# A change to a kernel

A Trainium2 kernel in Tile for eight cores. Each change is traced through the code before it is run; then its result is given, and at the end why.

## The reference

~~~python
import numpy as np
import jax
import jax.numpy as jnp
def _softmax(x, axis=-1):
    return jax.nn.softmax(x, axis=axis)
def _gelu(x):
    return jax.nn.gelu(x, approximate=True)
def _silu(x):
    return jax.nn.silu(x)
def _sigmoid(x):
    return jax.nn.sigmoid(x)
def _layernorm(x, axis=-1, eps=1e-05):
    m = jnp.mean(x, axis=axis, keepdims=True)
    v = jnp.var(x, axis=axis, keepdims=True)
    return (x - m) / jnp.sqrt(v + eps)
def _scatter_add(tgt, idx, src, axis=0):
    return tgt.at[idx].add(src)
def _segment_sum(src, seg, n):
    return jax.ops.segment_sum(src, seg, n)
kernel_name = 'mk_adaln_d1_jaxref_r8_66064e'
def setup_float32(seed: int=0):
    np.random.seed(seed)
    _w = jnp.asarray
    def _L0_attn_setup():
        import jax, jax.numpy as jnp
        import numpy as np
        H = 16
        def _split_heads(t):
            B, N, D = t.shape
            return t.reshape(B, N, H, D // H).transpose(0, 2, 1, 3)
        key = jax.random.key(0)
        ks = jax.random.split(key, 9)
        B, N, D = (4, 512, 128)
        mk = lambda k, shape: jax.random.normal(k, shape, dtype=jnp.float32) * 0.02
        return {'x': jax.random.normal(ks[0], (B, N, D), dtype=jnp.float32), 'Wq': mk(ks[1], (D, D)), 'bq': mk(ks[2], (D,)), 'Wk': mk(ks[3], (D, D)), 'bk': mk(ks[4], (D,)), 'Wv': mk(ks[5], (D, D)), 'bv': mk(ks[6], (D,)), 'Wo': mk(ks[7], (D, D)), 'bo': mk(ks[8], (D,))}
    _L0_attn_in = _L0_attn_setup()
    def _L0_ffn_setup():
        import jax, jax.numpy as jnp
        import numpy as np
        D = 128
        E = 8
        K = 2
        DF = 512
        B, S = (2, 256)
        EPS_LN = 1e-05
        EPS_TOPK = 1e-08
        def _xavier(key, shape, fan_in, fan_out, dtype=jnp.float32):
            bound = float(np.sqrt(6.0 / (fan_in + fan_out)))
            return jax.random.uniform(key, shape, dtype, -bound, bound)
        key = jax.random.key(0)
        kx, kg, k1, k2 = jax.random.split(key, 4)
        return {'x': jax.random.normal(kx, (B, S, D), jnp.float32), 'gamma': jnp.ones((D,), jnp.float32), 'beta': jnp.zeros((D,), jnp.float32), 'Wg': _xavier(kg, (E, D), D, E), 'bg': jnp.zeros((E,), jnp.float32), 'W1': _xavier(k1, (E, DF, D), D, DF), 'b1': jnp.zeros((E, DF), jnp.float32), 'W2': _xavier(k2, (E, D, DF), DF, D), 'b2': jnp.zeros((E, D), jnp.float32)}
    _L0_ffn_in = _L0_ffn_setup()
    _L0_c = _w((lambda *s: np.random.randn(*s).astype(np.float32) * 0.05)(8, 128))
    _L0_wmod = _w((lambda *s: np.random.randn(*s).astype(np.float32) * 0.05)(128, 6 * 128) * 128 ** (-0.5))
    _d = {'L0_attn_x': _L0_attn_in['x'], 'L0_attn_Wq': _L0_attn_in['Wq'], 'L0_attn_bq': _L0_attn_in['bq'], 'L0_attn_Wk': _L0_attn_in['Wk'], 'L0_attn_bk': _L0_attn_in['bk'], 'L0_attn_Wv': _L0_attn_in['Wv'], 'L0_attn_bv': _L0_attn_in['bv'], 'L0_attn_Wo': _L0_attn_in['Wo'], 'L0_attn_bo': _L0_attn_in['bo'], 'L0_ffn_gamma': _L0_ffn_in['gamma'], 'L0_ffn_beta': _L0_ffn_in['beta'], 'L0_ffn_Wg': _L0_ffn_in['Wg'], 'L0_ffn_bg': _L0_ffn_in['bg'], 'L0_ffn_W1': _L0_ffn_in['W1'], 'L0_ffn_b1': _L0_ffn_in['b1'], 'L0_ffn_W2': _L0_ffn_in['W2'], 'L0_ffn_b2': _L0_ffn_in['b2'], 'L0_c': _L0_c, 'L0_wmod': _L0_wmod}
    _x0 = _d['L0_attn_x']
    _d['L0_attn_x'] = jax.random.normal(jax.random.fold_in(jax.random.key(0), 1), (8, 512, 128), dtype=_x0.dtype)
    del _x0
    return _d
def reference_float32(L0_attn_x, L0_attn_Wq, L0_attn_bq, L0_attn_Wk, L0_attn_bk, L0_attn_Wv, L0_attn_bv, L0_attn_Wo, L0_attn_bo, L0_ffn_gamma, L0_ffn_beta, L0_ffn_Wg, L0_ffn_bg, L0_ffn_W1, L0_ffn_b1, L0_ffn_W2, L0_ffn_b2, L0_c, L0_wmod):
    def _L0_attn_ref(x, Wq, bq, Wk, bk, Wv, bv, Wo, bo):
        import jax, jax.numpy as jnp
        import numpy as np
        H = 16
        def _split_heads(t):
            B, N, D = t.shape
            return t.reshape(B, N, H, D // H).transpose(0, 2, 1, 3)
        B, N, D = x.shape
        d_head = D // H
        s = (d_head ** 0.5) ** (-0.25)
        q = _split_heads(x @ Wq + bq)
        _ = x @ Wk + bk
        v = _split_heads(x @ Wv + bv)
        q = jax.nn.softmax(q, axis=-1) * s
        k = jax.nn.softmax(q, axis=-2) * s
        ctx = jnp.einsum('bhnd,bhne->bhde', k, v)
        attn = jnp.einsum('bhnd,bhde->bhne', q, ctx)
        attn = attn.transpose(0, 2, 1, 3).reshape(B, N, D)
        return attn @ Wo + bo
    def _L0_ffn_ref(x, gamma, beta, Wg, bg, W1, b1, W2, b2):
        import jax, jax.numpy as jnp
        import numpy as np
        D = 128
        E = 8
        K = 2
        DF = 512
        B, S = (2, 256)
        EPS_LN = 1e-05
        EPS_TOPK = 1e-08
        def _xavier(key, shape, fan_in, fan_out, dtype=jnp.float32):
            bound = float(np.sqrt(6.0 / (fan_in + fan_out)))
            return jax.random.uniform(key, shape, dtype, -bound, bound)
        b, s, d = x.shape
        mu = jnp.mean(x, axis=-1, keepdims=True)
        var = jnp.mean((x - mu) ** 2, axis=-1, keepdims=True)
        xn = (x - mu) / jnp.sqrt(var + EPS_LN) * gamma + beta
        xf = xn.reshape(-1, d)
        logits = xf @ Wg.T + bg
        probs = jax.nn.softmax(logits, axis=-1)
        tp, ti = jax.lax.top_k(probs, K)
        tp = tp / (jnp.sum(tp, axis=-1, keepdims=True) + EPS_TOPK)
        w = jnp.sum(jax.nn.one_hot(ti, E, dtype=xf.dtype) * tp[..., None], axis=1)
        h = jax.nn.gelu(jnp.einsum('td,efd->tef', xf, W1) + b1, approximate=False)
        y = jnp.einsum('tef,edf->ted', h, W2) + b2
        out = jnp.einsum('ted,te->td', y, w)
        return x + out.reshape(b, s, d)
    x = L0_attn_x
    mod = (_silu(L0_c) @ L0_wmod).reshape(L0_c.shape[0], 6, 1, -1)
    sa, ca, ga, sb, cb, gb = (mod[:, 0], mod[:, 1], mod[:, 2], mod[:, 3], mod[:, 4], mod[:, 5])
    ga = (2 * (ga >= 0) - 1) * jnp.maximum(jnp.abs(ga), 0.25)
    gb = (2 * (gb >= 0) - 1) * jnp.maximum(jnp.abs(gb), 0.25)
    h = _layernorm(x, axis=-1) * (1 + ca) + sa
    x = x + ga * _L0_attn_ref(h, L0_attn_Wq, L0_attn_bq, L0_attn_Wk, L0_attn_bk, L0_attn_Wv, L0_attn_bv, L0_attn_Wo, L0_attn_bo)
    h = _layernorm(x, axis=-1) * (1 + cb) + sb
    x = x + gb * _L0_ffn_ref(h, L0_ffn_gamma, L0_ffn_beta, L0_ffn_Wg, L0_ffn_bg, L0_ffn_W1, L0_ffn_b1, L0_ffn_W2, L0_ffn_b2)
    return x
_drawn_inputs = setup_float32
def setup_float32(seed=0):
    import zlib
    import numpy as np
    out = dict(_drawn_inputs(seed))
    spreads = {'L0_ffn_gamma': (1.0, 0.2),
     'L0_ffn_beta': (0.0, 0.307),
     'L0_ffn_bg': (0.0, 0.529),
     'L0_ffn_b1': (0.0, 0.526),
     'L0_ffn_b2': (0.0, 0.432)}
    factors = {'L0_attn_Wq': 8.0,
     'L0_attn_bq': 8.0,
     'L0_attn_Wv': 8.0,
     'L0_attn_bv': 8.0,
     'L0_attn_Wo': 8.0,
     'L0_attn_bo': 8.0}
    for name, (base, spread) in spreads.items():
        noise = np.random.default_rng([zlib.crc32(name.encode()), seed]).standard_normal(out[name].shape)
        drawn = base * np.exp(spread * noise) if base else spread * noise
        out[name] = jnp.asarray(drawn.astype(out[name].dtype))
    for name, factor in factors.items():
        out[name] = (out[name] * factor).astype(out[name].dtype)
    return out
def setup_inputs():
    return {k: jnp.asarray(v).astype(jnp.bfloat16) for k, v in setup_float32(0).items()}
def reference(**inputs):
    out = reference_float32(**{k: v.astype(jnp.float32) for k, v in inputs.items()})
    return jax.tree.map(lambda v: v.astype(jnp.bfloat16), out)
~~~

## The kernel

This version passes the check below.

~~~python
import contextlib
from concourse import mybir
F32 = mybir.dt.float32
BF = mybir.dt.bfloat16
ALU = mybir.AluOpType
ACT = mybir.ActivationFunctionType
AX = mybir.AxisListType
ET = mybir.EngineType
def input_shard_spec():
    ax = ("core_a", "core_b", "hbm")
    return {"L0_attn_x": (ax, None, None), "L0_c": (ax, None)}
def kernel(tc, ins, outs):
    nc = tc.nc
    with contextlib.ExitStack() as ctx:
        ctx.enter_context(tc.manual_schedule(engines={ET.Activation, ET.PE, ET.DVE, ET.Pool, ET.SP}))
        _body(tc, nc, ins, outs[0], ctx)
def _body(tc, nc, ins, out, ctx):
    V, S, G, T, SP = nc.vector, nc.scalar, nc.gpsimd, nc.tensor, nc.sync
    P, J, D, H, E, DF = 128, 4, 128, 16, 8, 512
    s = float((8 ** 0.5) ** (-0.25))
    cp = ctx.enter_context(tc.tile_pool(name="const", bufs=1))
    wp = ctx.enter_context(tc.tile_pool(name="work", bufs=1))
    gp = ctx.enter_context(tc.tile_pool(name="gel", bufs=7))
    ph = ctx.enter_context(tc.psum_pool(name="ph", bufs=3))
    pt = ctx.enter_context(tc.psum_pool(name="pt", bufs=2))
    py = ctx.enter_context(tc.psum_pool(name="py", bufs=3))
    def c(shape, dt, name):
        return cp.tile(shape, dt, name=name)
    def w_(shape, dt, name):
        return wp.tile(shape, dt, name=name)
    S.preload_act_table_set("natural_log_exp_and_others")
    x = c([P, J, D], BF, "x")
    SP.dma_start(out=x[:], in_=ins["L0_attn_x"][0].rearrange("(p j) d -> p j d", p=P))
    ccol = c([P, 1], BF, "ccol")
    gam = c([P, 2], BF, "gam")
    wmod = c([P, 6, D], BF, "wmod")
    wqv = c([P, 2, D], BF, "wqv")
    b1 = c([1, E * DF], BF, "b1")
    with nc.allow_non_contiguous_dma(reason="128 element columns"):
        S.dma_start(out=ccol[:], in_=ins["L0_c"].rearrange("o d -> d o"))
        S.dma_start(out=wmod[:], in_=ins["L0_wmod"].rearrange("d (k f) -> d k f", k=6))
        SP.dma_start(out=wqv[:, 0, :], in_=ins["L0_attn_Wq"][:, :])
        SP.dma_start(out=wqv[:, 1, :], in_=ins["L0_attn_Wv"][:, :])
        SP.dma_start(out=gam[:, 0:1], in_=ins["L0_ffn_gamma"].rearrange("(d o) -> d o", o=1))
        SP.dma_start(out=gam[:, 1:2], in_=ins["L0_ffn_beta"].rearrange("(d o) -> d o", o=1))
        SP.dma_start(out=b1[:], in_=ins["L0_ffn_b1"].rearrange("(o e) f -> o (e f)", o=1))
    w1t = c([P, 1, E * DF], BF, "w1t")
    SP.dma_start_transpose(out=w1t[:], in_=ins["L0_ffn_W1"].rearrange("e f d -> (e f) d"))
    wo = c([P, D], BF, "wo")
    SP.dma_start(out=wo[:], in_=ins["L0_attn_Wo"][:, :])
    bo = c([1, D], BF, "bo")
    SP.dma_start(out=bo[:], in_=ins["L0_attn_bo"][None, :])
    wg = c([E, D], BF, "wg")
    SP.dma_start(out=wg[:], in_=ins["L0_ffn_Wg"][:, :])
    bg = c([1, E], BF, "bg")
    SP.dma_start(out=bg[:], in_=ins["L0_ffn_bg"][None, :])
    b2 = c([E, D], BF, "b2")
    SP.dma_start(out=b2[:], in_=ins["L0_ffn_b2"][:, :])
    w2t = c([P, 4, E * D], BF, "w2t")
    SP.dma_start_transpose(out=w2t[:], in_=ins["L0_ffn_W2"].rearrange("e d f -> (e d) f"))
    bqv = c([P, 2, D], BF, "bqv")
    G.memset(bqv[:], 0.0)
    G.dma_start(out=bqv[0:1, 0, :], in_=ins["L0_attn_bq"][None, :])
    G.dma_start(out=bqv[0:1, 1, :], in_=ins["L0_attn_bv"][None, :])
    ident = c([P, P], BF, "ident")
    G.memset(ident[:], 0.0)
    G.affine_select(out=ident[:], in_=ident[:], compare_op=ALU.not_equal, fill=1.0, base=0,
                    pattern=[[-1, P]], channel_multiplier=1)
    drop = c([P, P], BF, "drop")
    G.affine_select(out=drop[:], in_=ident[:], compare_op=ALU.not_equal, fill=-1.0, base=-127,
                    pattern=[[0, P]], channel_multiplier=1)
    mask = c([P, H, 8], BF, "mask")
    G.memset(mask[:], s * s)
    G.affine_select(out=mask[:], in_=mask[:], compare_op=ALU.is_ge, fill=0.0, base=0,
                    pattern=[[-8, H], [0, 8]], channel_multiplier=1)
    G.affine_select(out=mask[:], in_=mask[:], compare_op=ALU.is_ge, fill=0.0, base=7,
                    pattern=[[8, H], [0, 8]], channel_multiplier=-1)
    half = c([P, 64], F32, "half")
    G.memset(half[:], -0.5)
    ones = c([P, P], BF, "ones")
    V.memset(ones[:], 1.0)
    negs = c([P, P], BF, "negs")
    V.memset(negs[:], -1.0)
    epst = c([P, 1], F32, "epst")
    V.memset(epst[:], 1e-5)
    elast = c([1, P], BF, "elast")
    V.memset(elast[:], 0.0)
    V.memset(elast[:, P - 1:P], 1.0)
    xn3 = w_([P, J, D], BF, "xn3")
    V.memset(xn3[:, :, D - 1:D], 1.0)
    def warm(n):
        dps = py.tile([P, 4, P], F32, name="dps", tag="y")
        for _ in range(n):
            T.matmul(dps[:], lhsT=ones[:], rhs=ones[:].unsqueeze(1).to_broadcast([P, 4, P]), start=True, stop=True)
    def rstd_act(var_ap, n, name):
        ln = w_([P, n], F32, name + "ln")
        S.activation(out=ln[:], in_=var_ap, func=ACT.Ln, bias=epst[:])
        r = w_([P, n], F32, name + "rs")
        S.activation(out=r[:], in_=ln[:], func=ACT.Exp, scale=-0.5)
        return r
    def rstd_of(var_ap, n, name):
        r = w_([P, n], F32, name + "rs")
        G.tensor_scalar_add(r[:], var_ap, 1e-5)
        G.tensor_tensor(out=r[:], in0=r[:], in1=half[:, 0:n], op=ALU.pow)
        return r
    st1 = w_([P, J, 6], F32, "st1")
    mv1 = w_([P, J, 2], F32, "mv1")
    xn1 = w_([P, J, D], BF, "xn1")
    h1t = w_([P, J, P], BF, "h1t")
    en = w_([P, 1], F32, "en")
    S.activation(out=en[:], in_=ccol[:], func=ACT.Exp, scale=-1.0)
    V.bn_stats(out=st1[:, 0, :], in_=x[:, 0, :])
    V.bn_stats(out=st1[:, 1, :], in_=x[:, 1, :])
    V.tensor_scalar_add(en[:], en[:], 1.0)
    V.bn_aggr(out=mv1[:, 0, :], in_=st1[:, 0, :])
    V.bn_aggr(out=mv1[:, 1, :], in_=st1[:, 1, :])
    V.reciprocal(en[:], en[:])
    V.bn_stats(out=st1[:, 2, :], in_=x[:, 2, :])
    sil = w_([P, 1], F32, "sil")
    V.tensor_tensor(out=sil[:], in0=en[:], in1=ccol[:], op=ALU.mult)
    V.bn_stats(out=st1[:, 3, :], in_=x[:, 3, :])
    shl = w_([P, 2], BF, "shl")
    V.tensor_copy(out=shl[:, 0:1], in_=sil[:])
    V.bn_aggr(out=mv1[:, 2, :], in_=st1[:, 2, :])
    V.bn_aggr(out=mv1[:, 3, :], in_=st1[:, 3, :])
    V.tensor_tensor(out=shl[:, 1:2], in0=sil[:], in1=shl[:, 0:1], op=ALU.subtract)
    r1 = [rstd_act(mv1[:, 2 * h:2 * h + 2, 1], 2, "l1%d" % h) for h in range(2)]
    warm(8)
    mcol_ps = pt.tile([P, 2], F32, name="mcol_ps", tag="t")
    for k in range(2):
        for i in range(2):
            T.matmul(mcol_ps[:, k:k + 1], lhsT=wmod[:, k, :], rhs=shl[:, i:i + 1], start=(i == 0), stop=(i == 1))
    def ln1(hf):
        h1_ps = pt.tile([P, 2, P], BF, name="h1_ps", tag="t")
        for i, j in enumerate((2 * hf, 2 * hf + 1)):
            V.tensor_scalar(out=xn1[:, j, :], in0=x[:, j, :], scalar1=mv1[:, j, 0:1], scalar2=r1[hf][:, i:i + 1],
                            op0=ALU.subtract, op1=ALU.mult)
            T.transpose(h1_ps[:, i, :], xn1[:, j, :], ident[:])
        return h1_ps
    h1a = ln1(0)
    mcol = w_([P, 2], F32, "mcol")
    V.tensor_copy(out=mcol[:, 0:1], in_=mcol_ps[:, 0:1])
    V.tensor_scalar_add(mcol[:, 1:2], mcol_ps[:, 1:2], 1.0)
    h1b = ln1(1)
    V.tensor_scalar(out=h1t[:, 0:2, :], in0=h1a[:], scalar1=mcol[:, 1:2], scalar2=mcol[:, 0:1],
                    op0=ALU.mult, op1=ALU.add)
    S.activation(out=h1t[:, 2:4, :], in_=h1b[:], func=ACT.Identity, scale=mcol[:, 1:2], bias=mcol[:, 0:1])
    q_ps = []
    for hf in range(2):
        qp = ph.tile([P, 2, 2, D], F32, name="qp", tag="h")
        q_ps.append(qp)
        T.matmul(qp[:], lhsT=ones[:], rhs=bqv[:].unsqueeze(1).to_broadcast([P, 2, 2, D]), start=True, stop=False)
    for hf in range(2):
        for i in range(2):
            T.matmul(q_ps[hf][:, i], lhsT=h1t[:, 2 * hf + i, :], rhs=wqv[:], start=False, stop=(i == 1))
    sbc = w_([P, 2, P], BF, "sbc")
    for i in range(2):
        V.tensor_copy(out=sbc[:, i, :], in_=shl[:, i:i + 1].to_broadcast([P, P]))
    gamf = c([P, 2], F32, "gamf")
    V.tensor_copy(out=gamf[:], in_=gam[:])
    R = c([P, P], BF, "R")
    V.tensor_scalar_mul(R[:], drop[:], gamf[:, 0:1])
    V.tensor_copy(out=R[:, P - 1:P], in_=gam[:, 1:2])
    w1f = c([P, E, DF], BF, "w1f")
    def fold_w1(ex):
        fp = ph.tile([P, DF], F32, name="fp", tag="h")
        T.matmul(fp[:], lhsT=R[:], rhs=w1t[:, 0, ex * DF:(ex + 1) * DF], start=True, stop=False)
        T.matmul(fp[:], lhsT=elast[:], rhs=b1[:, ex * DF:(ex + 1) * DF], start=False, stop=True)
        S.copy(out=w1f[:, ex, :], in_=fp[:])
    mrow_ps = py.tile([P, 4, D], F32, name="mrow_ps", tag="y")
    for i in range(2):
        T.matmul(mrow_ps[:], lhsT=sbc[:, i, :], rhs=wmod[:, 2:6, :], start=(i == 0), stop=(i == 1))
    warm(1)
    v = w_([P, J, D], BF, "v")
    qs = w_([P, J, H, 8], BF, "qs")
    qt = w_([P, J, P], BF, "qt")
    mneg = w_([P, 2], F32, "mneg")
    mr = c([P, 4, D], F32, "mr")
    qmax = w_([P, J, H], F32, "qmax")
    qd = w_([P, J, H, 8], F32, "qd")
    e = w_([P, J, H, 8], BF, "e")
    es = w_([P, J, H], F32, "es")
    hs = [slice(0, 2), slice(2, 4)]
    B4 = [P, 2, H, 8]
    for hf in range(2):
        q5 = q_ps[hf][:, :, 0, :].rearrange("p j (h c) -> p j h c", c=8)
        V.tensor_reduce(out=qmax[:, hs[hf]], in_=q5, axis=AX.X, op=ALU.max)
    for hf in range(2):
        q5 = q_ps[hf][:, :, 0, :].rearrange("p j (h c) -> p j h c", c=8)
        V.tensor_tensor(out=qd[:, hs[hf]], in0=q5, in1=qmax[:, hs[hf]].unsqueeze(3).to_broadcast(B4), op=ALU.subtract)
        if hf == 0:
            S.copy(out=mr[:, 0, :], in_=mrow_ps[:, 0, :])
        S.activation(out=e[:, hs[hf]], in_=qd[:, hs[hf]], func=ACT.Exp)
    for hf in range(2):
        S.copy(out=v[:, hs[hf], :], in_=q_ps[hf][:, :, 1, :])
    S.copy(out=mr[:, 1:4, :], in_=mrow_ps[:, 1:4, :])
    qsf = qs[:].rearrange("p j h c -> p j (h c)")
    V.tensor_reduce(out=es[:, hs[0]], in_=e[:, hs[0]], axis=AX.X, op=ALU.add)
    V.reciprocal(es[:, hs[0]], es[:, hs[0]])
    V.tensor_reduce(out=es[:, hs[1]], in_=e[:, hs[1]], axis=AX.X, op=ALU.add)
    V.tensor_tensor(out=qs[:, hs[0]], in0=e[:, hs[0]], in1=es[:, hs[0]].unsqueeze(3).to_broadcast(B4), op=ALU.mult)
    V.reciprocal(es[:, hs[1]], es[:, hs[1]])
    V.tensor_tensor(out=qs[:, hs[1]], in0=e[:, hs[1]], in1=es[:, hs[1]].unsqueeze(3).to_broadcast(B4), op=ALU.mult)
    fold_w1(0)
    warm(2)
    wgt_ps = pt.tile([P, E], BF, name="wgt_ps", tag="t")
    T.transpose(wgt_ps[:], wg[:], ident[0:E, 0:E])
    wgt = c([P, E], BF, "wgt")
    S.copy(out=wgt[:], in_=wgt_ps[:])
    wgf_ps = pt.tile([P, E], F32, name="wgf_ps", tag="t")
    T.matmul(wgf_ps[:], lhsT=R[:], rhs=wgt[:], start=True, stop=False)
    T.matmul(wgf_ps[:], lhsT=elast[:], rhs=bg[:], start=False, stop=True)
    wghl = c([P, 2, E], BF, "wghl")
    S.copy(out=wghl[:, 0, :], in_=wgf_ps[:])
    wgf = c([P, E], F32, "wgf")
    S.copy(out=wgf[:], in_=wgf_ps[:])
    fold_w1(1)
    kin_ps = py.tile([P, J, D], F32, name="kin_ps", tag="y")
    qtps = []
    for hf in range(2):
        qtp = pt.tile([P, 2, P], BF, name="qtp", tag="t")
        for i in range(2):
            T.transpose(qtp[:, i, :], qsf[:, 2 * hf + i, :], ident[:])
        V.tensor_reduce(out=mneg[:, hf:hf + 1], in_=qtp[:], axis=AX.XY, op=ALU.max)
        qtps.append(qtp)
        if hf == 0:
            fold_w1(2)
    T.matmul(kin_ps[:], lhsT=ident[:], rhs=qsf, start=True, stop=False)
    fold_w1(3)
    gt = c([P, 4, D], F32, "gt")
    gates = c([P, 2, D], F32, "gates")
    wog = c([P, D], BF, "wog")
    bog = c([P, D], BF, "bog")
    G.memset(bog[:], 0.0)
    def gate(i, k):
        g = mr[:, k, :]
        G.tensor_scalar(out=gt[:, 2 + i, :], in0=g, scalar1=0.0, scalar2=2.0, op0=ALU.is_ge, op1=ALU.mult)
        G.tensor_scalar_add(gt[:, 2 + i, :], gt[:, 2 + i, :], -1.0)
        G.tensor_tensor(out=gt[:, i, :], in0=gt[:, 2 + i, :], in1=g, op=ALU.mult)
        G.tensor_scalar_max(gt[:, i, :], gt[:, i, :], 0.25)
        G.tensor_tensor(out=gates[:, i, :], in0=gt[:, 2 + i, :], in1=gt[:, i, :], op=ALU.mult)
    gate(0, 0)
    G.tensor_tensor(out=wog[:], in0=wo[:], in1=gates[:, 0, :], op=ALU.mult)
    G.tensor_tensor(out=bog[0:1, :], in0=bo[:], in1=gates[0:1, 0, :], op=ALU.mult)
    G.tensor_scalar_add(mr[:, 2, :], mr[:, 2, :], 1.0)
    gate(1, 3)
    G.tensor_tensor(out=wghl[:, 1, :], in0=wgf[:], in1=wghl[:, 0, :], op=ALU.subtract)
    mbc = w_([P, P], BF, "mbc")
    V.scalar_tensor_tensor(out=mbc[:], in0=mneg[:, 0:1].to_broadcast([P, P]), scalar=mneg[:, 1:2], in1=negs[:],
                           op0=ALU.max, op1=ALU.mult)
    T.matmul(kin_ps[:], lhsT=mbc[:], rhs=ident[:].unsqueeze(1).to_broadcast([P, J, D]), start=False, stop=True)
    ek = w_([P, J, D], BF, "ek")
    S.activation(out=ek[:], in_=kin_ps[:], func=ACT.Exp, scale=s)
    for hf in range(2):
        S.copy(out=qt[:, hs[hf], :], in_=qtps[hf][:])
    warm(2)
    x1_ps = []
    for hf in range(2):
        xp = py.tile([P, 2, D], F32, name="xp", tag="y")
        x1_ps.append(xp)
        T.matmul(xp[:], lhsT=ident[:], rhs=x[:, hs[hf], :], start=True, stop=False)
        T.matmul(xp[:], lhsT=ones[:], rhs=bog[:].unsqueeze(1).to_broadcast([P, 2, D]), start=False, stop=False)
        if hf == 0:
            ct_ps = ph.tile([P, P], F32, name="ct_ps", tag="h")
            sum_ps = pt.tile([P, 1], F32, name="sum_ps", tag="t")
            for j in range(J):
                T.matmul(ct_ps[:], lhsT=v[:, j, :], rhs=ek[:, j, :], start=(j == 0), stop=(j == J - 1))
            for j in range(J):
                T.matmul(sum_ps[:], lhsT=ek[:, j, :], rhs=ones[:, 0:1], start=(j == 0), stop=(j == J - 1))
    fold_w1(4)
    ct = w_([P, P], BF, "ct")
    V.tensor_tensor(out=ct[:], in0=ct_ps[:], in1=mask[:].rearrange("p h c -> p (h c)"), op=ALU.mult)
    rk = w_([P, 1], F32, "rk")
    V.reciprocal(rk[:], sum_ps[:])
    m_ps = ph.tile([P, D], F32, name="m_ps", tag="h")
    T.matmul(m_ps[:], lhsT=ct[:], rhs=wog[:], start=True, stop=True)
    fold_w1(5)
    mm = w_([P, D], BF, "mm")
    V.tensor_scalar_mul(mm[:], m_ps[:], rk[:])
    for j in range(J):
        T.matmul(x1_ps[j // 2][:, j % 2, :], lhsT=qt[:, j, :], rhs=mm[:], start=False, stop=(j % 2 == 1))
    warm(2)
    st2 = w_([P, J, 6], F32, "st2")
    mv2 = w_([P, J, 2], F32, "mv2")
    st3 = w_([P, J, 6], F32, "st3")
    mv3 = w_([P, J, 2], F32, "mv3")
    t1 = w_([P, J, D], F32, "t1")
    h2 = w_([P, J, D], F32, "h2")
    x1s = w_([P, J, D], F32, "x1s")
    xft = w_([P, J, P], BF, "xft")
    def X1(j):
        return x1_ps[j // 2][:, j % 2, :]
    def bn(j, st, mv, src):
        V.bn_stats(out=st[:, j, :], in_=src)
    def T1(j):
        V.scalar_tensor_tensor(out=t1[:, j, :], in0=X1(j), scalar=mv2[:, j, 0:1], in1=mr[:, 2, :],
                               op0=ALU.subtract, op1=ALU.mult)
    def H2(j):
        V.scalar_tensor_tensor(out=h2[:, j, :], in0=t1[:, j, :], scalar=r2[j], in1=mr[:, 1, :],
                               op0=ALU.mult, op1=ALU.add)
    def XN3(j):
        V.tensor_scalar(out=xn3[:, j, 0:D - 1], in0=h2[:, j, 0:D - 1], scalar1=mv3[:, j, 0:1],
                        scalar2=r3[j], op0=ALU.subtract, op1=ALU.mult)
    def AG(j, mv, st):
        V.bn_aggr(out=mv[:, j, :], in_=st[:, j, :])
    r2 = [None] * J
    r3 = [None] * J
    def R2(j, f):
        r = f(mv2[:, j:j + 2, 1], 2, "r2%d" % j)
        r2[j], r2[j + 1] = r[:, 0:1], r[:, 1:2]
    def R3(j, n, f):
        r = f(mv3[:, j:j + n, 1], n, "r3%d" % j)
        for k in range(n):
            r3[j + k] = r[:, k:k + 1]
    def B2(j):
        bn(j, st2, mv2, X1(j))
    def B3(j):
        bn(j, st3, mv3, h2[:, j, :])
    def XFT(j, eng=None):
        xf_ps = pt.tile([P, P], BF, name="xf_ps", tag="t")
        T.transpose(xf_ps[:], xn3[:, j, :], ident[:])
        if eng is V:
            V.tensor_copy(out=xft[:, j, :], in_=xf_ps[:])
        else:
            S.copy(out=xft[:, j, :], in_=xf_ps[:])
    B2(0)
    B2(1)
    AG(0, mv2, st2)
    AG(1, mv2, st2)
    R2(0, rstd_act)
    T1(0)
    B2(2)
    B2(3)
    S.copy(out=x1s[:, 0:2, :], in_=x1_ps[0][:])
    H2(0)
    AG(2, mv2, st2)
    B3(0)
    AG(3, mv2, st2)
    R2(2, rstd_of)
    AG(0, mv3, st3)
    fold_w1(6)
    R3(0, 1, rstd_act)
    S.preload_act_table(ACT.Gelu)
    warm(4)
    T1(1)
    H2(1)
    XN3(0)
    B3(1)
    XFT(0, V)
    AG(1, mv3, st3)
    R3(1, 1, rstd_of)
    w2g = c([P, 4, 2, D], BF, "w2g")
    w2v = w2t[:].rearrange("p f (e d) -> p f e d", e=E)
    late = [lambda: T1(2), lambda: XN3(1)]
    later = [lambda: T1(3), lambda: H2(2), lambda: H2(3), lambda: B3(2), lambda: B3(3),
             lambda: (AG(2, mv3, st3), AG(3, mv3, st3), R3(2, 2, rstd_of))]
    def weave(steps, other):
        for k, st in enumerate(steps):
            st()
            if other and k in (4, 6):
                other.pop(0)()
    w = w_([P, J, E], F32, "w")
    mine = w_([P, J, D], BF, "mine")
    def logits(j, n):
        lg = pt.tile([P, n, E], F32, name="lg_ps", tag="t")
        for i in range(n):
            for k in range(2):
                T.matmul(lg[:, i, :], lhsT=xft[:, j + i, :], rhs=wghl[:, k, :], start=(k == 0), stop=(k == 1))
        return lg
    def gating(hf, n, lg):
        h = slice(hf, hf + n)
        n3 = [P, n, E]
        t8, ld, sel, th, dn, pe = [w_(n3, F32, "%s%d" % (k, hf)) for k in ("t8", "ld", "sel", "th", "dn", "pe")]
        zs = w_([P, n, 2], F32, "zs%d" % hf)
        den = w_([P, n], F32, "den%d" % hf)
        return [
            lambda: [V.max(out=t8[:, i, :], in_=lg[:, i, :]) for i in range(n)],
            lambda: (V.tensor_tensor(out=ld[:], in0=lg[:], in1=t8[:, :, 0:1].to_broadcast(n3), op=ALU.subtract),
                     S.activation(out=th[:], in_=ld[:], func=ACT.Tanh, scale=0.5)),
            lambda: V.tensor_tensor(out=sel[:], in0=lg[:], in1=t8[:, :, 1:2].to_broadcast(n3), op=ALU.is_ge),
            lambda: V.tensor_scalar(out=dn[:], in0=th[:], scalar1=-1.0, scalar2=1.0, op0=ALU.mult, op1=ALU.add),
            lambda: V.reciprocal(dn[:], dn[:]),
            lambda: V.scalar_tensor_tensor(out=pe[:], in0=th[:], scalar=1.0, in1=dn[:], op0=ALU.add, op1=ALU.mult),
            lambda: V.tensor_reduce(out=zs[:, :, 0], in_=pe[:], axis=AX.X, op=ALU.add),
            lambda: V.tensor_tensor(out=pe[:], in0=pe[:], in1=sel[:], op=ALU.mult),
            lambda: V.tensor_reduce(out=zs[:, :, 1], in_=pe[:], axis=AX.X, op=ALU.add),
            lambda: V.scalar_tensor_tensor(out=den[:], in0=zs[:, :, 0], scalar=1e-8, in1=zs[:, :, 1], op0=ALU.mult,
                                           op1=ALU.add),
            lambda: V.reciprocal(den[:], den[:]),
            lambda: V.tensor_tensor(out=w[:, h, :], in0=pe[:], in1=den[:].unsqueeze(2).to_broadcast(n3), op=ALU.mult),
        ]
    def bias2(j, n):
        wb = w_([P, n, E], BF, "wb%d" % j)
        V.tensor_copy(out=wb[:], in_=w[:, j:j + n, :])
        wt_ps = pt.tile([E, n, P], BF, name="wt_ps", tag="t")
        for i in range(n):
            T.transpose(wt_ps[:, i, :], wb[:, i, :], ident[:])
        wt = w_([E, n, P], BF, "wt%d" % j)
        V.tensor_copy(out=wt[:], in_=wt_ps[:])
        return wt
    def bias2_add(j, n, wt):
        ab_ps = pt.tile([P, n, D], F32, name="ab_ps", tag="t")
        for i in range(n):
            T.matmul(ab_ps[:, i, :], lhsT=wt[:, i, :], rhs=b2[:], start=True, stop=True)
        V.tensor_tensor(out=h2[:, j:j + n, :], in0=ab_ps[:], in1=h2[:, j:j + n, :], op=ALU.add)
        for i in range(n):
            resid(j + i)
    gs = {}
    acc = w_([P, J, D], F32, "acc")
    def up(n):
        j, ex = divmod(n, E)
        hps = ph.tile([P, 4, P], F32, name="hps", tag="h")
        for f in range(4):
            T.matmul(hps[:, f, :], lhsT=w1f[:, ex, f * P:(f + 1) * P], rhs=xft[:, j, :], start=True, stop=True)
        gs[n] = gp.tile([P, 4, P], BF, name="g")
        S.activation(out=gs[n][:], in_=hps[:], func=ACT.Gelu)
    def down(n):
        j, ex = divmod(n, E)
        last = j == J - 1
        yps = py.tile([P, D], F32, name="yps", tag="y")
        for f in range(4):
            T.matmul(yps[:], lhsT=gs[n][:, f, :],
                     rhs=w2g[:, f, ex - E + 2, :] if last and ex >= E - 2 else w2v[:, f, ex, :],
                     start=(f == 0), stop=(f == 3))
        if ex == 0:
            V.tensor_scalar_mul(acc[:, j, :], yps[:], w[:, j, 0:1])
        else:
            dst = mine if last and ex == E - 1 else acc
            V.scalar_tensor_tensor(out=dst[:, j, :], in0=yps[:], scalar=w[:, j, ex:ex + 1], in1=acc[:, j, :],
                                   op0=ALU.mult, op1=ALU.add)
        if last and ex == E - 3:
            V.tensor_tensor(out=acc[:, j, :], in0=acc[:, j, :], in1=gates[:, 1, :], op=ALU.mult)
            V.tensor_tensor(out=acc[:, j, :], in0=acc[:, j, :], in1=x1s[:, j, :], op=ALU.add)
        if not last and ex == E - 1:
            G.tensor_tensor(out=acc[:, j, :], in0=acc[:, j, :], in1=gates[:, 1, :], op=ALU.mult)
            G.tensor_tensor(out=mine[:, j, :], in0=acc[:, j, :], in1=x1s[:, j, :], op=ALU.add)
    def resid(j):
        G.tensor_tensor(out=h2[:, j, :], in0=h2[:, j, :], in1=gates[:, 1, :], op=ALU.mult)
        G.tensor_tensor(out=x1s[:, j, :], in0=x1s[:, j, :], in1=h2[:, j, :], op=ALU.add)
    N = J * E
    LOOK = 4
    every = [w_([P, 8, D], BF, "every%d" % j) for j in range(J)]
    dq = []
    def run(k):
        for _ in range(k):
            if dq:
                dq.pop(0)()
    wts = {}
    for n in range(N + LOOK):
        if n == 1:
            fold_w1(7)
            S.copy(out=x1s[:, 2:4, :], in_=x1_ps[1][:])
        if n == 5:
            XFT(1)
        if n == 12:
            XFT(2)
            XFT(3)
        if n < N:
            up(n)
        if n == 0:
            weave(gating(0, 1, logits(0, 1)), late)
        if n == 5:
            dq += later
        if n == 6:
            dq += gating(1, 1, logits(1, 1))
        if n == 11:
            dq += [lambda: XN3(2), lambda: XN3(3)]
            run(99)
        if n == 13:
            dq += gating(2, 2, logits(2, 2))
        if n == 14:
            for k in range(2):
                G.tensor_tensor(out=w2g[:, :, k, :], in0=w2v[:, :, E - 2 + k, :],
                                in1=gates[:, 1, :].unsqueeze(1).to_broadcast([P, 4, D]), op=ALU.mult)
        if n == 19:
            run(99)
        for k, j, cnt in ((9, 0, 1), (14, 1, 1), (22, 2, 2)):
            if n == k:
                wts[j] = bias2(j, cnt)
            if n == k + 2:
                bias2_add(j, cnt, wts[j])
        if n >= LOOK:
            down(n - LOOK)
            run(3 if n < 11 else 2)
    with tc.collective(replica_groups=[list(range(8))], shared_outs=[t[:] for t in every], sems=J) as cc:
        for j in range(J):
            cc.remote_dma_broadcast_einops(every[j][:], mine[:, j, :], remote_sem=cc.sems[j], repeat="R p f -> S p R f")
            cc.wait_inc(cc.sems[j], 16, acquire=[every[j][:]])
    ov = out.rearrange("r (p j) d -> p j r d", p=P)
    for j in range(J):
        SP.dma_start(out=ov[:, j], in_=every[j][:])
~~~

## The check

Each version is built for the chip and then run in the instruction-level simulator with its race detector on. The run must end, and the outputs must be finite and agree with the reference within bounds. A version can fail by a data race, a semaphore race, a deadlock, NaN or inf, wrong values, a read of memory that it has not written, or a refusal by the build. The simulator fills memory that was never written with NaN and refuses most reads of bytes that still belong to an earlier tile. Tile gives a tile its slot at its first write; tiles of one tag take their slots in the order in which the code first writes them, while other ready work may be reordered; a deadlock over slots is found when the kernel is built.

## Change 1, to the kernel above

~~~diff
--- before.py
+++ after.py
@@ -162,11 +162,13 @@
     V.tensor_scalar_mul(R[:], drop[:], gamf[:, 0:1])
     V.tensor_copy(out=R[:, P - 1:P], in_=gam[:, 1:2])
     w1f = c([P, E, DF], BF, "w1f")
-    def fold_w1(ex):
-        fp = ph.tile([P, DF], F32, name="fp", tag="h")
-        T.matmul(fp[:], lhsT=R[:], rhs=w1t[:, 0, ex * DF:(ex + 1) * DF], start=True, stop=False)
-        T.matmul(fp[:], lhsT=elast[:], rhs=b1[:, ex * DF:(ex + 1) * DF], start=False, stop=True)
-        S.copy(out=w1f[:, ex, :], in_=fp[:])
+    fps = {}
+    def fold_pe(ex):
+        fps[ex] = ph.tile([P, DF], F32, name="fp", tag="h")
+        T.matmul(fps[ex][:], lhsT=R[:], rhs=w1t[:, 0, ex * DF:(ex + 1) * DF], start=True, stop=False)
+        T.matmul(fps[ex][:], lhsT=elast[:], rhs=b1[:, ex * DF:(ex + 1) * DF], start=False, stop=True)
+    def fold_ev(ex):
+        S.copy(out=w1f[:, ex, :], in_=fps[ex][:])
     mrow_ps = py.tile([P, 4, D], F32, name="mrow_ps", tag="y")
     for i in range(2):
         T.matmul(mrow_ps[:], lhsT=sbc[:, i, :], rhs=wmod[:, 2:6, :], start=(i == 0), stop=(i == 1))
@@ -201,20 +203,13 @@
     V.tensor_tensor(out=qs[:, hs[0]], in0=e[:, hs[0]], in1=es[:, hs[0]].unsqueeze(3).to_broadcast(B4), op=ALU.mult)
     V.reciprocal(es[:, hs[1]], es[:, hs[1]])
     V.tensor_tensor(out=qs[:, hs[1]], in0=e[:, hs[1]], in1=es[:, hs[1]].unsqueeze(3).to_broadcast(B4), op=ALU.mult)
-    fold_w1(0)
-    warm(2)
-    wgt_ps = pt.tile([P, E], BF, name="wgt_ps", tag="t")
-    T.transpose(wgt_ps[:], wg[:], ident[0:E, 0:E])
-    wgt = c([P, E], BF, "wgt")
-    S.copy(out=wgt[:], in_=wgt_ps[:])
-    wgf_ps = pt.tile([P, E], F32, name="wgf_ps", tag="t")
-    T.matmul(wgf_ps[:], lhsT=R[:], rhs=wgt[:], start=True, stop=False)
-    T.matmul(wgf_ps[:], lhsT=elast[:], rhs=bg[:], start=False, stop=True)
-    wghl = c([P, 2, E], BF, "wghl")
-    S.copy(out=wghl[:, 0, :], in_=wgf_ps[:])
-    wgf = c([P, E], F32, "wgf")
-    S.copy(out=wgf[:], in_=wgf_ps[:])
-    fold_w1(1)
+    late_ps = py.tile([P, 2, P], F32, name="late_ps", tag="y")
+    for _ in range(2):
+        T.matmul(late_ps[:], lhsT=ones[:], rhs=e[:, 0:2], start=True, stop=True)
+    fold_pe(0)
+    fold_ev(0)
+    fold_pe(1)
+    fold_ev(1)
     kin_ps = py.tile([P, J, D], F32, name="kin_ps", tag="y")
     qtps = []
     for hf in range(2):
@@ -224,9 +219,10 @@
         V.tensor_reduce(out=mneg[:, hf:hf + 1], in_=qtp[:], axis=AX.XY, op=ALU.max)
         qtps.append(qtp)
         if hf == 0:
-            fold_w1(2)
+            fold_pe(2)
+            fold_ev(2)
     T.matmul(kin_ps[:], lhsT=ident[:], rhs=qsf, start=True, stop=False)
-    fold_w1(3)
+    fold_pe(3)
     gt = c([P, 4, D], F32, "gt")
     gates = c([P, 2, D], F32, "gates")
     wog = c([P, D], BF, "wog")
@@ -244,7 +240,6 @@
     G.tensor_tensor(out=bog[0:1, :], in0=bo[:], in1=gates[0:1, 0, :], op=ALU.mult)
     G.tensor_scalar_add(mr[:, 2, :], mr[:, 2, :], 1.0)
     gate(1, 3)
-    G.tensor_tensor(out=wghl[:, 1, :], in0=wgf[:], in1=wghl[:, 0, :], op=ALU.subtract)
     mbc = w_([P, P], BF, "mbc")
     V.scalar_tensor_tensor(out=mbc[:], in0=mneg[:, 0:1].to_broadcast([P, P]), scalar=mneg[:, 1:2], in1=negs[:],
                            op0=ALU.max, op1=ALU.mult)
@@ -253,33 +248,46 @@
     S.activation(out=ek[:], in_=kin_ps[:], func=ACT.Exp, scale=s)
     for hf in range(2):
         S.copy(out=qt[:, hs[hf], :], in_=qtps[hf][:])
-    warm(2)
+    wgt_ps = pt.tile([P, E], BF, name="wgt_ps", tag="t")
+    T.transpose(wgt_ps[:], wg[:], ident[0:E, 0:E])
+    wgt = c([P, E], BF, "wgt")
+    S.copy(out=wgt[:], in_=wgt_ps[:])
+    fold_ev(3)
+    warm(1)
     x1_ps = []
     for hf in range(2):
         xp = py.tile([P, 2, D], F32, name="xp", tag="y")
         x1_ps.append(xp)
         T.matmul(xp[:], lhsT=ident[:], rhs=x[:, hs[hf], :], start=True, stop=False)
         T.matmul(xp[:], lhsT=ones[:], rhs=bog[:].unsqueeze(1).to_broadcast([P, 2, D]), start=False, stop=False)
-        if hf == 0:
-            ct_ps = ph.tile([P, P], F32, name="ct_ps", tag="h")
-            sum_ps = pt.tile([P, 1], F32, name="sum_ps", tag="t")
-            for j in range(J):
-                T.matmul(ct_ps[:], lhsT=v[:, j, :], rhs=ek[:, j, :], start=(j == 0), stop=(j == J - 1))
-            for j in range(J):
-                T.matmul(sum_ps[:], lhsT=ek[:, j, :], rhs=ones[:, 0:1], start=(j == 0), stop=(j == J - 1))
-    fold_w1(4)
+    ct_ps = ph.tile([P, P], F32, name="ct_ps", tag="h")
+    sum_ps = pt.tile([P, 1], F32, name="sum_ps", tag="t")
+    for j in range(J):
+        T.matmul(ct_ps[:], lhsT=v[:, j, :], rhs=ek[:, j, :], start=(j == 0), stop=(j == J - 1))
+    for j in range(J):
+        T.matmul(sum_ps[:], lhsT=ek[:, j, :], rhs=ones[:, 0:1], start=(j == 0), stop=(j == J - 1))
     ct = w_([P, P], BF, "ct")
     V.tensor_tensor(out=ct[:], in0=ct_ps[:], in1=mask[:].rearrange("p h c -> p (h c)"), op=ALU.mult)
     rk = w_([P, 1], F32, "rk")
     V.reciprocal(rk[:], sum_ps[:])
     m_ps = ph.tile([P, D], F32, name="m_ps", tag="h")
     T.matmul(m_ps[:], lhsT=ct[:], rhs=wog[:], start=True, stop=True)
-    fold_w1(5)
     mm = w_([P, D], BF, "mm")
     V.tensor_scalar_mul(mm[:], m_ps[:], rk[:])
     for j in range(J):
         T.matmul(x1_ps[j // 2][:, j % 2, :], lhsT=qt[:, j, :], rhs=mm[:], start=False, stop=(j % 2 == 1))
-    warm(2)
+    wgf_ps = pt.tile([P, E], F32, name="wgf_ps", tag="t")
+    T.matmul(wgf_ps[:], lhsT=R[:], rhs=wgt[:], start=True, stop=False)
+    T.matmul(wgf_ps[:], lhsT=elast[:], rhs=bg[:], start=False, stop=True)
+    wghl = c([P, 2, E], BF, "wghl")
+    S.copy(out=wghl[:, 0, :], in_=wgf_ps[:])
+    wgf = c([P, E], F32, "wgf")
+    S.copy(out=wgf[:], in_=wgf_ps[:])
+    G.tensor_tensor(out=wghl[:, 1, :], in0=wgf[:], in1=wghl[:, 0, :], op=ALU.subtract)
+    fold_pe(4)
+    fold_pe(5)
+    fold_pe(6)
+    fold_ev(4)
     st2 = w_([P, J, 6], F32, "st2")
     mv2 = w_([P, J, 2], F32, "mv2")
     st3 = w_([P, J, 6], F32, "st3")
@@ -331,17 +339,17 @@
     T1(0)
     B2(2)
     B2(3)
-    S.copy(out=x1s[:, 0:2, :], in_=x1_ps[0][:])
+    fold_ev(5)
+    fold_ev(6)
     H2(0)
     AG(2, mv2, st2)
     B3(0)
     AG(3, mv2, st2)
     R2(2, rstd_of)
     AG(0, mv3, st3)
-    fold_w1(6)
     R3(0, 1, rstd_act)
     S.preload_act_table(ACT.Gelu)
-    warm(4)
+    warm(2)
     T1(1)
     H2(1)
     XN3(0)
@@ -351,13 +359,12 @@
     R3(1, 1, rstd_of)
     w2g = c([P, 4, 2, D], BF, "w2g")
     w2v = w2t[:].rearrange("p f (e d) -> p f e d", e=E)
-    late = [lambda: T1(2), lambda: XN3(1)]
-    later = [lambda: T1(3), lambda: H2(2), lambda: H2(3), lambda: B3(2), lambda: B3(3),
-             lambda: (AG(2, mv3, st3), AG(3, mv3, st3), R3(2, 2, rstd_of))]
+    late = [lambda: T1(2), lambda: T1(3), lambda: H2(2), lambda: H2(3), lambda: B3(2), lambda: XN3(1), lambda: B3(3),
+            lambda: (AG(2, mv3, st3), AG(3, mv3, st3), R3(2, 2, rstd_of))]
     def weave(steps, other):
         for k, st in enumerate(steps):
             st()
-            if other and k in (4, 6):
+            if other and k >= 2:
                 other.pop(0)()
     w = w_([P, J, E], F32, "w")
     mine = w_([P, J, D], BF, "mine")
@@ -448,40 +455,38 @@
     wts = {}
     for n in range(N + LOOK):
         if n == 1:
-            fold_w1(7)
-            S.copy(out=x1s[:, 2:4, :], in_=x1_ps[1][:])
-        if n == 5:
+            fold_pe(7)
+        if n == 4:
             XFT(1)
-        if n == 12:
+        if n == 7:
+            XN3(2)
+            XN3(3)
             XFT(2)
             XFT(3)
         if n < N:
             up(n)
         if n == 0:
             weave(gating(0, 1, logits(0, 1)), late)
-        if n == 5:
-            dq += later
-        if n == 6:
-            dq += gating(1, 1, logits(1, 1))
-        if n == 11:
-            dq += [lambda: XN3(2), lambda: XN3(3)]
-            run(99)
-        if n == 13:
-            dq += gating(2, 2, logits(2, 2))
+            S.copy(out=x1s[:, 0:2, :], in_=x1_ps[0][:])
+        if n == 1:
+            S.copy(out=x1s[:, 2:4, :], in_=x1_ps[1][:])
+            fold_ev(7)
+        if n == 8:
+            dq += gating(1, 3, logits(1, 3))
         if n == 14:
             for k in range(2):
                 G.tensor_tensor(out=w2g[:, :, k, :], in0=w2v[:, :, E - 2 + k, :],
                                 in1=gates[:, 1, :].unsqueeze(1).to_broadcast([P, 4, D]), op=ALU.mult)
-        if n == 19:
+        if n == 12:
             run(99)
-        for k, j, cnt in ((9, 0, 1), (14, 1, 1), (22, 2, 2)):
+        for k, j, cnt in ((14, 0, 2), (20, 2, 2)):
             if n == k:
                 wts[j] = bias2(j, cnt)
             if n == k + 2:
                 bias2_add(j, cnt, wts[j])
         if n >= LOOK:
             down(n - LOOK)
-            run(3 if n < 11 else 2)
+            run(3)
     with tc.collective(replica_groups=[list(range(8))], shared_outs=[t[:] for t in every], sems=J) as cc:
         for j in range(J):
             cc.remote_dma_broadcast_einops(every[j][:], mine[:, j, :], remote_sem=cc.sems[j], repeat="R p f -> S p R f")
~~~

### Trace

1. The diff, hunk by hunk.
 - `fold_w1` splits into `fold_pe` (tag "h", matmuls) and `fold_ev` (S copy into `w1f`), joined by `fps`.
 - After the softmax: a new `late_ps` (tag "y", [128,2,128] F32, 1 KiB) replaces `warm(2)`; the `wgt`/`wgf` block leaves.
 - `fold_pe(3)` loses its copy until later.
 - The `wghl[:, 1, :]` subtraction moves.
 - `wgt_ps`, `fold_ev(3)` and `warm(1)` sit after the `qt` copies; `ct_ps`/`sum_ps` follow both `xp` tiles; `wgf_ps` and folds 4, 5, 6 follow the x1 matmuls.
 - `x1s[:, 0:2]` copy moves to n == 0; folds 5 and 6 are evacuated in its place; `warm(4)` becomes `warm(2)`.
 - `late`/`later` merge; `weave` pops at every k >= 2.
 - Main loop: XFT(1) at 4, XN3/XFT of 2 and 3 at 7, one gating of three blocks at 8, bias steps `((14, 0, 2), (20, 2, 2))`, `run(3)`.

2. Does tag "h" (3 slots) deadlock? First writes: qp0, qp1, fp0, fp1, fp2, fp3, ct_ps, m_ps, fp4, fp5, fp6, hps0, fp7, hps1, hps2, hps3.
 - fp1 and fp2 need qp0 and qp1, last read by the `v` copies, written earlier. fp3 needs `fold_ev(0)`, ct_ps needs `fold_ev(1)`, m_ps needs `fold_ev(2)`: all earlier.
 - fp4 needs `fold_ev(3)`, placed before `warm(1)`. fp5 needs the `ct` product; fp6 needs `mm`.
 - hps0 needs `fold_ev(4)`, fp7 `fold_ev(5)`, hps1 `fold_ev(6)`, hps2 the Gelu of hps0, hps3 the Gelu of hps1, written at n == 1, ahead of n = 3.
 Every release precedes its claimant in code order. No cycle.

3. Tag "t" (2 slots): mcol_ps, h1a, h1b, qtp0, qtp1, wgt_ps, sum_ps, wgf_ps, xf0, lg0, xf1, xf2, xf3, lg1.
 wgt_ps needs qtp0, whose last reader is the `qt` copy just before it; sum_ps needs the second such copy. wgf_ps needs `wgt`'s copy, xf0 needs `V.reciprocal(rk[:], sum_ps[:])`, and lg0 needs the two copies of wgf_ps. xf2 at n = 7 needs lg0, whose V readers are all emitted in n = 0. Closed.

4. Tag "y" (3 slots): dps, mrow_ps, dps, late_ps, kin_ps, dps, xp0, xp1, dps, yps0.
 late_ps and kin_ps each reuse a dps, which only PE touches. The next dps and xp0 take the slots of late_ps and mrow_ps (the `mr` copies are earlier), and xp1 kin_ps's, after `ek`. The warm-up and then yps0 at n = 4 have the third slot. xp0 and xp1 are released after T1(0..3) and the copies at n = 0 and n = 1, before yps1 and yps2 at n = 5 and 6. Closed.

5. Is the new `late_ps` matmul legal? Its rhs `e[:, 0:2]` is [128,2,16,8] BF, 256 contiguous elements per partition, matching 256 F32 output columns, within one bank by the Trainium skill's PSUM page. `e` for hs[0] is written by an Exp above. Only the rank differs from the output's; the count agrees. Nothing reads late_ps.

6. Are the rearranged LN values ready? `weave` has 12 steps, so k = 2..11 gives 10 pops for 8 entries of `late`: T1(2), T1(3), H2(2), H2(3), B3(2), XN3(1), B3(3), then the aggregate with R3(2, 2). r2[2], r2[3] and r3[1] were set before the loop; r3[2], r3[3] are set at k = 9. XN3(2) and XN3(3) at n = 7 therefore find them. XFT(1) at n = 4 precedes up(8), and XFT(2) at 7 precedes up(16). `wghl[:, 1, :]` is written by G before logits(0, 1).

7. Does the gating of three blocks finish in time? `dq` gets 12 entries at n = 8; `run(3)` at n = 8, 9, 10, 11 empties it. down(8), the first to read `w[:, 1, 0:1]`, is at n = 12. The slice is `slice(1, 4)`, and names such as "t81" occur once. Closed.

8. `w1f` before its readers: up(4) needs expert 4, copied before the loop; up(7) at n = 7 needs expert 7, copied at n = 1. Closed.

9. The bias hunk. Who reads what `resid` writes? `resid(j)` does `h2 *= gates` and `x1s[:, j, :] += h2`: this is where gb times the FFN's inner residual and the b2 term enter. The consumer for j < 3 is in `down`: `if not last and ex == E - 1:` followed by `G.tensor_tensor(out=mine[:, j, :], in0=acc[:, j, :], in1=x1s[:, j, :], op=ALU.add)`.
 - j = 0, ex = 7 is down(7), at n = 11. Before: entry (9, 0, 1) ran `bias2_add(0, 1, ...)` at n = 11, and that loop stands above `down(n - LOOK)` in the same trip, so `x1s[:, 0]` was complete.
 - After: entry (14, 0, 2) runs `bias2` at n = 14 and `bias2_add` at n = 16. At n = 11 `x1s[:, 0]` still holds only the copy of x1_ps made at n = 0. `mine[:, 0, :]` becomes x1 + gb * acc, without gb * (h2 + b2 term).
 - At n = 16 `resid(0)` updates `x1s[:, 0]`, but no later line rewrites `mine[:, 0, :]` or reads `x1s[:, 0]` again.

10. Remaining blocks: j = 1 is consumed by down(15) at n = 19, after 16. j = 2 goes with down(23) at n = 27, after 22. j = 3 is read at ex = 5, down(29), n = 33. Only j = 0 is early.

11. Could another failure kind arise from that order? `x1s[:, 0]` is written at n = 0, so the read at n = 11 is of initialised bytes. G performs both the add and the later `resid`, and Tile tracks the write after the read. The values are finite. Size: |gb| >= 0.25, and h2 is a layer-normed row near unit scale, so a quarter of the rows lose a term of about 0.25 per element.

12. Forecast: slots, tables and fold order close. The premature read of `x1s[:, 0]` in down(7) is fixed by code order and occurs on every schedule, leaving finite wrong rows for j = 0 on every core's block.

Verdict before the run: it gives wrong values (chance of passing: 3 in 100).

### Result

The version gave wrong values.

~~~text
AssertionError: relative error 1.269925e-01 > 2e-2
assert 0.12699253848641148 < 0.02
~~~

## Trying a fix

Steps 9 and 10 found this fault: the relative error 1.269925e-01 against 2e-2 fits `mine[:, 0, :]` built at n = 11 from an `x1s[:, 0]` that `resid(0)` completes only at n = 16. A repair has to run block 0's `bias2_add` by n = 11, while `w[:, 1]` is complete only after that trip's `down`, so the pair must be split.

~~~diff
--- before.py
+++ after.py
@@ -480,5 +480,5 @@
         if n == 12:
             run(99)
-        for k, j, cnt in ((14, 0, 2), (20, 2, 2)):
+        for k, j, cnt in ((9, 0, 1), (14, 1, 1), (20, 2, 2)):
             if n == k:
                 wts[j] = bias2(j, cnt)
~~~

`resid(0)` now runs at n = 11 above `down(7)`, and `resid(1)` at n = 16 before `down(15)` at n = 19. Weights of block 0 exist since n = 0. In tag "t" the n = 9 `wt_ps` takes the slot of the last `xf_ps`, and `ab_ps` that of the gating logits, whose three readers are popped at n = 8. Names stay distinct. The remaining risk is a second fault in the reordered schedule that the wrong values hid, which the slot recount makes unlikely. Chance of passing: 93 in 100.

The patched version passed the check.

The run confirms that timely bias steps restore the values; the patched version was not run on a chip. The patch cures the fault and gives up the merged bias step of blocks 0 and 1. "has to run block 0's `bias2_add` by n = 11" is too strong: the `G.tensor_tensor` pair in `down` could instead move after `resid`, before the collective. "three readers" are three steps: `V.max` alone is three instructions.

## Why change 1 failed

Tile keeps the written order of a read and a later write, so a read written before the update takes the old value. Neither the build nor the race detector objects to that order; only the comparison with the reference shows it. The rule comes from the code. Before the change, the entry `(9, 0, 1)` protected these lines: its `bias2_add` stood above `down(n - LOOK)` in the same trip. The stale read is what the changed code asks for, and a chip would compute the same wrong rows (not run).

The trace in hindsight. The forecast was right, and by the real cause. Step 9 decided it, and step 10 limited it to block 0, as the pass with only the bias table changed bears out. Recounted and confirmed: the first-write orders of tags "h", "t" and "y" as far as listed, 10 pops for 8 entries of `late`, 12 entries emptied by `run(3)` at n = 8 to 11, and down(15), down(23) and down(29) at n = 19, 27 and 33. Step 11's size estimate fits the printed error. The message does not say which rows were wrong. The trace named no second fault, and the patched version showed none.

To carry over. When a software-pipelined loop's step table is retimed, list for each entry the trip of its last in-place write and the trip of the reader that consumes the buffer, block by block, since merging two blocks' steps can push the first block's write past its reader.
